# A change to a kernel

A Trainium2 kernel in raw Bass. Each change is traced through the code before it is run; then its result is given, and at the end why.

## The inputs

From the reference program:

~~~python
kernel_name = 'mk_flamingo_gated_d2_seqx_r4_99f862'
~~~

The reference program's inputs, by name, type and shape:

~~~text
x: float32 [4, 512, 512]
ctx_2048: float32 [4, 512, 512]
g_xattn: float32 [2]
g_ffn: float32 [2]
L0_ffn_w_gate: float32 [512, 8]
L0_ffn_wi_0: float32 [8, 512, 256]
L0_ffn_wi_1: float32 [8, 512, 256]
L0_ffn_wo: float32 [8, 256, 512]
L1_xattn_decay: float32 []
L1_xattn_W_in: float32 [512, 512]
L1_xattn_b_in: float32 [512]
L1_xattn_W_out: float32 [512, 512]
L1_xattn_b_out: float32 [512]
L1_xattn_gamma: float32 [512]
L1_xattn_beta: float32 [512]
L1_ffn_Wr: float32 [512, 64]
L1_ffn_router_bias: float32 [64]
L1_ffn_Wg: float32 [64, 512, 128]
L1_ffn_Wu: float32 [64, 512, 128]
L1_ffn_Wd: float32 [64, 128, 512]
L1_ffn_Sg: float32 [2, 512, 512]
L1_ffn_Su: float32 [2, 512, 512]
L1_ffn_Sd: float32 [2, 512, 512]
~~~

## The kernel

This version passes the check below. Parts that the changes do not touch are left out, as marked.

~~~python
from contextlib import ExitStack
import concourse.bass as bass
from concourse import mybir
F32 = mybir.dt.float32
F32R = mybir.dt.float32r
BF16 = mybir.dt.bfloat16
I32 = mybir.dt.int32
U32 = mybir.dt.uint32
ALU = mybir.AluOpType
ACT = mybir.ActivationFunctionType
AX = mybir.AxisListType
P = 128
B, SEQ, D = 4, 512, 512
TILES = B * SEQ // P
TPB = SEQ // P
DB = D // P
HEAD = 64
# ... lines 18 to 32 left out
SUMS = 2
EARLY_ROWS = 1
AT_ONCE = 1
def need(eng, sem, value, alone=0):
    if not isinstance(value, int):
        if alone:
            eng.wait_ge(sem, alone)
        eng.wait_ge(sem, value)
    elif value > 0:
        eng.wait_ge(sem, value)
# ... lines 43 to 46 left out
def valid(*tiles, n=TILES):
    return all(not isinstance(k, int) or 0 <= k < n for k in tiles)
def steps(eng, step, n, ring, lead, tail):
    first, last = max(-(-lead // ring), -(-4 // ring)), (n - lead) // ring
    for i in range(-lead, first * ring):
        step(i, i // ring, i % ring)
    with eng.Fori(first, last) as u:
# ... lines 54 to 57 left out
def build(nc, A, out):
    ctx = ExitStack()
    with ctx:
        def sb(name, shape, dt=F32, c=ctx, side=None):
            return c.enter_context(nc.sbuf_tensor(name, shape, dt, side=side))
        bank = [ctx.enter_context(nc.psum_tensor(f"bank{n}", [P, 512], F32)) for n in range(8)]
        x_sb = sb("x_sb", [P, TILES, D])
        ident = sb("ident", [P, P])
        identb = sb("identb", [P, P], BF16)
        onesb = sb("onesb", [P, P], BF16)
        before = sb("before", [P, P], BF16)
# ... lines 69 to 79 left out
        split_space = sb("split_space", [P, B * D], F32R)
# ... lines 81 to 91 left out
        sums1 = nc.dram_tensor("sums1", (B * SEQ, D), F32, kind="Internal").ap()
        out_rows = out.rearrange("b t d -> (b t) d")
        out_begun = ctx.enter_context(nc.semaphore("out_begun"))
        arena0 = ExitStack()
        later = ExitStack()
        with arena0:
# ... lines 98 to 108 left out
            with held:
                T["zeros"] = sb("zeros", [P, XW], F32, held)
# ... lines 111 to 139 left out
def attention(nc, A, T):
    c = ExitStack()
    with c:
        def sb(name, shape, dt=F32):
            return c.enter_context(nc.sbuf_tensor(name, shape, dt))
        def sem(name):
            return c.enter_context(nc.semaphore(name))
        x_sb, bank = T["x_sb"], T["bank"]
        ident, identb, onesb, before = T["ident"], T["identb"], T["onesb"], T["before"]
        gates, iota_e, base0, rowid = T["gates"], T["iota_e"], T["base0"], T["rowid"]
        w01, wo0, s_w0, s_zero1 = T["w01"], T["wo0"], T["s_w0"], T["s_zero1"]
        zeros, chosen = T["zeros"], T["chosen"]
        kd = T["wout"][:].rearrange("p (s h) d -> p s h d", s=2)
        xn = sb("xn", [P, 2, D])
        q = sb("q", [P, D])
        vT = sb("vT", [P, 2, 4, 3, HEAD])
        negmax = sb("negmax", [P, 2, 8], BF16)
# ... lines 157 to 186 left out
        cnt, ntf, nti = sb("cnt", [P, E0]), T["ntf0"], sb("nti", [P, E0], I32)
        cum = sb("cum", [1, E0])
        texp, tskip, trow = (sb(n, [1, L0_TILES]) for n in ("texp", "tskip", "trow"))
        csum = sb("csum", [P, 1])
        past = sb("past", [1, L0_TILES, E0])
        iota_i = iota_e[0:1, 0:L0_TILES]
        bin_col, woutT = T["bin_col"], T["summary"]
# ... lines 194 to 199 stand in the diff
        v_loaded = [sem("v_loaded_even"), sem("v_loaded_odd")]
        consts_ready, gates_ready = sem("consts_ready"), sem("gates_ready")
        pm_full, pm_read = sem("pm_full"), sem("pm_read")
        k_hi_ready, k_lo_ready, q_ready = sem("k_hi_ready"), sem("k_lo_ready"), sem("q_ready")
        q_hi_ready, q_split, recip_ready = sem("q_hi_ready"), sem("q_split"), sem("recip_ready")
        var_ready, ln2_ready, xn_ready = sem("var_ready"), sem("ln2_ready"), sem("xn_ready")
        ctx_loaded = [sem(f"ctx_loaded_{n}") for n in range(TILES // 4)]
# ... lines 207 to 213 stand in the diff
        slot_ready = sem("slot_ready")
        scattered = T["scattered0"]
        pS, pO, pM, pT = bank[0:2], bank[2:6], bank[6], bank[7]
        x_v = A["x"].rearrange("b (t p) d -> p (b t) d", p=P)
        ctx_at = [T["wout"][:, n, :] for n in range(4)] + [ctx_late[:, n, :] for n in range(TILES - 4)]
        c_v = A["ctx_2048"].rearrange("b (t p) d -> p (b t) d", p=P)
        first_rough = (pM, pO[2], pO[3], pT)
# ... lines 221 to 228 left out
        def load_k(eng, t, slot):
            at = A["ctx_2048"].rearrange("b (g h c) d -> (b g) h c d", h=2, c=HEAD)
            src = at[t] if isinstance(t, int) else at[bass.ds(t, 1)].rearrange("o h c d -> h (o c) d")
            for h in range(2):
                for half_ in range(2):
                    eng.dma_start(kd[half_ * HEAD:half_ * HEAD + HEAD, slot, h, :], src[h]).then_inc(kd_loaded[slot], 16)
# ... lines 235 to 239 left out
        def pad(eng, experts_):
            eng.wait_ge(pad_ready, 1)
            for e in experts_:
                first = eng.value_load(padrow[0:1, e:e + 1], min_val=0, max_val=TAB0_ROWS - P)
                eng.dma_start(T["tab0"][bass.ds(first, P), :], zeros[:, 0:D]).then_inc(T["s_padded"], 16)
        @block.sync
        def _(sp):
# ... lines 247 to 263 left out
            def behind(u):
# ... lines 265 to 269 left out
                for n in range(2):
                    chunk = t1[u * 2 + n] if isinstance(u, int) else \
                        t1[bass.ds(u * 2 + n, 1)].rearrange("o p r d -> p (o r) d")
                    sp.dma_start(chunk, zeros[:].unsqueeze(1).broadcast_to(
                        [P, E1 * CAP1 // (ZERO_CHUNKS * P), XW])).then_inc(s_zero1, 16)
                chunk = sums[u] if isinstance(u, int) else sums[bass.ds(u, 1)].rearrange("o p r d -> p (o r) d")
                sp.dma_start(chunk, zeros[:, 0:D].unsqueeze(1).broadcast_to(
                    [P, B * SEQ // (E0 * P), D])).then_inc(s_zero1, 16)
            with sp.Fori(1, TILES // 2) as u:
                for n in range(2):
                    t = u * 2 + n
                    sp.wait_ge(k_lo_ready, t - 1)
                    load_k(sp, t, n)
                    if n == 0:
                        behind(u)
                    sp.wait_ge(p_used, u * 16 + (n * 8 - 8))
                    load_v(sp, t, n)
            behind(0)
            sp.dma_start(T["tab0"][DUMMY_ROW:, :].rearrange("(r p) d -> p r d", p=P),
                         zeros[:, 0:D].unsqueeze(1).broadcast_to([P, E0, D])).then_inc(s_zero1, 16)
# ... lines 290 to 301 stand in the diff
            sp.dma_start(T["win"][:], A["W_in_turned"].rearrange("(b p) d -> p b d", p=P)).then_inc(T["s_win"], 16)
            pad(sp, range(0, 3))
        @block.gpsimd
        def _(pool):
            nc.gpsimd.memset(ident[:], 0.0)
            nc.gpsimd.memset(onesb[:], 1.0)
            nc.gpsimd.memset(zeros[:], 0.0)
            pool.drain()
            nc.gpsimd.iota(zeros[:, D:D + 1].bitcast(I32), [[0, 1]], base=NO_TOKEN, channel_multiplier=1)
# ... lines 311 to 321 left out
                           allow_small_or_imprecise_dtypes=True)
            nc.gpsimd.iota(rowid[:], [[0, 1]], base=0, channel_multiplier=1, allow_small_or_imprecise_dtypes=True)
            pool.drain()
            nc.gpsimd.affine_select(ident[:], ident[:], [[-1, P]], ALU.not_equal, 1.0, base=0, channel_multiplier=1)
            nc.gpsimd.affine_select(flip[:], flip[:], [[1, P]], ALU.not_equal, 1.0, base=1 - P, channel_multiplier=1)
            nc.gpsimd.affine_select(before[:], onesb[:], [[1, P]], ALU.is_ge, 0.0, base=-1, channel_multiplier=-1)
            pool.drain()
            nc.gpsimd.tensor_copy(identb[:], ident[:])
            pool.drain()
            nc.gpsimd.engine_nop().then_inc(consts_ready, 1)
# ... lines 332 to 338 stand in the diff
                s = k % 2
                pool.wait_ge(q_hi_ready, k + 1)
                for h in range(2):
                    hp, other = (slice(HEAD * n, HEAD * n + HEAD) for n in (h, 1 - h))
                    last = nc.gpsimd.tensor_tensor(q_parts[other, s, h, :], q[hp, :], q_parts[hp, s, h, :], ALU.subtract)
                last.then_inc(q_split, 1)
                pool.drain()
            for i in range(-3, TILES + 3):
                if valid(i - 3):
# ... lines 348 to 352 left out
                if i == TILES + 2:
                    pool.wait_ge(pad_ready, 1)
                    for e in range(6, E0):
                        nc.gpsimd.indirect_dma_start(T["tab0"], bass.IndirectOffsetOnAxis(padrow[:, e:e + 1], 0),
                                                     zeros[:, 0:D], None).then_inc(T["s_padded_too"], 16)
                if valid(i + 2):
                    s = i % 2
                    need(pool, q_split, i + 2)
                    nc.gpsimd.tensor_scalar(q[:], x_sb[:, i + 2, :], ln1[:, s, 0:1], ln1[:, s, 1:2],
                                            ALU.mult, ALU.add).then_inc(q_ready, 1)
                if valid(i + 1):
                    low_half(i + 1, 0)
                if valid(i - 1):
                    pool.wait_ge(po_read, i)
                    for n in range(2):
                        cols_ = slice(n * D // 2, (n + 1) * D // 2)
                        pool.wait_ge(recip_ready, 2 * i + n - 1)
                        last = nc.gpsimd.tensor_tensor(attn[:, cols_], attn[:, cols_], numer[:, cols_], ALU.mult)
                    if i == TILES:
                        last.then_inc(x1_ready, 1)
                    else:
                        pool.drain()
                        nc.gpsimd.tensor_tensor(x_sb[:, i - 1, :], x_sb[:, i - 1, :], attn[:],
                                                ALU.add).then_inc(x1_ready, 1)
                if valid(i + 1):
                    low_half(i + 1, 1)
                if valid(i + 2) and i < 0:
                    pool.drain()
                    low_query(i + 2)
                cols = [n for n, k in enumerate((i - 1, i + 3)) if valid(k)]
                if cols:
                    a, z = cols[0], cols[-1] + 1
                    pool.wait_ge(var_ready, i + 4)
                    nc.gpsimd.tensor_tensor(rstd[:, a:z], ve[:, a:z], power[:, a:z], ALU.pow)
                    pool.drain()
                    for n, ln in ((0, ln2[:, (i - 1) % 2]), (1, ln1[:, (i + 3) % 2])):
                        if n in cols:
                            if n == 0:
                                need(pool, xn_ready, i - 2)
                            nc.gpsimd.tensor_copy(ln[:, 0:1], rstd[:, n:n + 1])
                            last = nc.gpsimd.tensor_scalar(ln[:, 1:2], mv[:, n, 0:1], rstd[:, n:n + 1], -1.0,
                                                           ALU.mult, ALU.mult)
                            if n == 0:
                                last.then_inc(ln2_ready, 1)
                    pool.drain()
                    nc.gpsimd.engine_nop().then_inc(ln_done, 1)
                if valid(i + 2) and i >= 0:
                    low_query(i + 2)
        @block.tensor
        def _(pe):
            pe.wait_ge(consts_ready, 1)
            pe.wait_ge(s_small, SMALL)
            def decay_column():
                pe.wait_ge(crow_ready, 1)
                for j in range(TPB):
                    last = nc.tensor.matmul(pM[:, j:j + 1], crow[0:1, j * P:j * P + P], ones[0:1, 0:1], start=True, stop=True)
# ... lines 409 to 420 left out
            def counts():
                nc.tensor.matmul(pS[0][:, 0:E0], onesb[:], mask[:, (TILES - 1) % 2, :], start=True, stop=False)
                nc.tensor.matmul(pS[0][:, 0:E0], onesb[:], chosen[:, (TILES - 1) % 2, :], start=False,
                                 stop=True).then_inc(cnt_full, 1)
            def weights_sum():
                pe.wait_ge(wsel_ready, 1)
                for j in range(TPB):
                    last = nc.tensor.matmul(pS[1][:, 0:1], ccol[:, 1, j:j + 1].broadcast_to([P, P]), ones[:, 0:1],
# ... lines 429 to 437 left out
                pe.wait_ge(T["ucol_ready"], 1)
                for n in range(EARLY_ROWS):
                    nc.tensor.matmul(T["bank"][6][0:B, :], ucol[:, n, :], T["win"][:, n, :], start=(n == 0), stop=False)
            def positions(i, o):
                need(pe, mask_ready, i - 2)
                nc.tensor.matmul(pT[:, 0:E0], before[:], mask[:, o, :], start=True, stop=False)
                nc.tensor.matmul(pT[:, 0:E0], onesb[:], chosen[:, o, :], start=False,
# ... lines 445 to 465 stand in the diff
                                 probs[:, sb_ % 2, h, :], start=(sb_ == 0), stop=(sb_ == 3)).then_inc(p_used, 1)
            def rough(k, s, m):
                h, t = m // 4, m % 4
                need(pe, pm_read, m + 1 - len(first_rough) if isinstance(k, int) and k == 0 else k * 8 + m)
                nc.tensor.matmul(rough_bank(k, m)[:], q_parts[:, s, h, t * P:t * P + P], k_hi[:, s, h, :],
                                 start=True, stop=True).then_inc(pm_full, 1)
            def step(i, u, odd):
# ... lines 473 to 482 stand in the diff
                    if isinstance(i, int) and (i, b) == (TILES - 1, 1):
                        decay_column()
                    if isinstance(i, int) and (i, b) == (TILES - 1, 3):
                        turned_column()
                    if b > 0 and valid(i + 1):
                        rough(i + 1, o, (None, 1, 3, 5)[b])
                    if b == 1 and valid(i):
# ... lines 490 to 497 stand in the diff
                            rough(i + 1, o, 6)
                    if b == 0 and valid(i - 3):
                        if not late:
                            positions(i, o)
                        if isinstance(i, int) and i == TILES + 2:
                            counts()
                    if valid(i + 1):
# ... lines 505 to 534 left out
        def _(act):
# ... lines 536 to 538 left out
            def step(i, u, odd):
                s, o = odd, 1 - odd
                for b in range(4):
                    if valid(i):
                        for h in range(2):
                            n = b * 2 + h
                            need(act, p_used, i * 8 + (n - 3))
                            need(act, s_full, i * 8 + (n + 1))
                            nc.scalar.activation(probs[:, b % 2, h, :], pS[h][:], ACT.Exp,
                                                 scale=1.0 / HEAD).then_inc(p_ready, 1)
                    if b == 0 and valid(i - 1):
                        need(act, x1_ready, i - 1)
                        need(act, p_used, i * 8)
                        nc.scalar.copy(attn[0:HEAD, :], pO[o * 2][HEAD:P, :])
                        nc.scalar.copy(attn[HEAD:P, :], pO[o * 2 + 1][0:HEAD, :]).then_inc(sums_ready, 1)
                    if b == 1 and valid(i - 1):
                        for h in range(2):
                            hp = slice(HEAD * h, HEAD * h + HEAD)
                            last = nc.scalar.activation(numer[hp, :], pO[o * 2 + h][hp, :], ACT.Copy, scale=gates[hp, 0:1])
                        last.then_inc(po_read, 1)
# ... lines 559 to 571 stand in the diff
                        last.then_inc(k_hi_ready, 1)
                    if b == 3 and valid(i - 1):
                        half_ = u + (odd - 1) // 2
                        need(act, ln2_ready, i, alone=1)
                        need(act, scattered[o], half_ * 32)
                        nc.scalar.activation(xn[:, o, :], row(x_sb, i - 1), ACT.Identity,
                                             scale=ln2[:, o, 0:1], bias=ln2[:, o, 1:2]).then_inc(xn_ready, 1)
            steps(act, step, TILES, 2, 2, 2)
            pad(act, range(3, 4))
            act.wait_ge(ctx_summed, 1)
            nc.scalar.copy(urow[:], pM[0:B, :]).then_inc(urow_ready, 1)
            pad(act, range(4, 5))
            act.wait_ge(uT_full, 1)
            nc.scalar.copy(ucol[:].rearrange("p n b -> p (n b)"), pM[:, 0:DB * B]).then_inc(T["ucol_ready"], 1)
            pad(act, range(5, 6))
# ... lines 587 to 592 stand in the diff
                dve.drain()
                nc.vector.reciprocal(kdec[:], decay[0:1, 2:3])
                dve.drain()
                nc.vector.tensor_tensor_scan(crow[:], kdec[:].broadcast_to([1, SEQ]), invt[:].broadcast_to([1, SEQ]),
                                             0.0, ALU.mult, ALU.add).then_inc(crow_ready, 1)
            def decay_columns():
                dve.wait_ge(col_full, 1)
                nc.vector.tensor_copy(ccol[:, 0, :], pM[:, 0:TPB]).then_inc(col_ready, 1)
                dve.wait_ge(col_full, 2)
                for j in range(TPB):
                    nc.vector.tensor_copy(ccol[:, 1, j:j + 1], pM[:, TPB - 1 - j:TPB - j])
                dve.drain()
                for b in range(B):
                    last = nc.vector.tensor_copy(wsel[:, b, :, b], ccol[:, 1, :])
                last.then_inc(wsel_ready, 1)
# ... lines 608 to 614 stand in the diff
                need(dve, lg_full, k + 1)
                nc.vector.tensor_copy(logits[:], pT[:, 0:E0])
                dve.drain()
                nc.vector.max(m8[:], logits[:])
            def choose(k, s):
                dve.drain()
                nc.vector.max_index(i8[:], m8[:], logits[:])
# ... lines 622 to 641 left out
            def step(i, u, odd):
# ... lines 643 to 645 left out
                cols = [n for n, k in enumerate((i - 1, i + 3)) if valid(k)]
                for m in range(8):
# ... lines 648 to 653 left out
                    if m < 3 and valid(i - 1):
                        dve.drain()
                        need(dve, sums_ready, i)
                        cols_ = (slice(0, D // 2), slice(D // 2, 3 * D // 4), slice(3 * D // 4, D))[m]
# ... lines 658 to 666 left out
                    if m == 4 and cols:
                        a, z = cols[0], cols[-1] + 1
# ... lines 669 to 676 left out
                        for n in cols:
# ... lines 678 to 688 left out
            def tiles_of_experts():
                dve.wait_ge(cnt_full, 1)
                nc.vector.tensor_copy(cnt[:], pS[0][:, 0:E0])
# ... lines 692 to 702 left out
                nc.vector.tensor_tensor(past[:], iota_i.unsqueeze(2).broadcast_to([1, L0_TILES, E0]),
                                        cum[:].unsqueeze(1).broadcast_to([1, L0_TILES, E0]), ALU.is_ge)
# ... lines 705 to 707 left out
                nc.vector.tensor_tensor(past[:], past[:], ntf[0:1, :].unsqueeze(1).broadcast_to([1, L0_TILES, E0]), ALU.mult)
# ... lines 709 to 712 left out
                nc.vector.tensor_tensor(tskip[:], iota_i, tskip[:], ALU.subtract)
# ... lines 714 to 718 left out
            def summed_bias():
                dve.wait_ge(sum_full, 1)
                nc.vector.tensor_copy(csum[:], pS[1][:, 0:1])
                dve.drain()
                dve.wait_ge(s_bias, 32)
# ... lines 724 to 726 left out
def mixture0(nc, A, T):
    c = ExitStack()
    with c:
        def sb(name, shape, dt=F32):
            return c.enter_context(nc.sbuf_tensor(name, shape, dt))
        def sem(name):
            return c.enter_context(nc.semaphore(name))
# ... lines 734 to 762 left out
        def blocks(w, first, n):
            return w[:, bass.ds(first, n), :]
# ... lines 765 to 794 left out
        def _(pool):
# ... lines 796 to 799 left out
            def step(i, u, q):
                e = expert(pool, tinfo, i)
                for m in range(MB):
                    need(pool, dn_hi_ready, i * MB + (m + 1))
                    nc.gpsimd.tensor_tensor(dn_lo[:, m, :], row(wo0, e * MB + m), dn_hi[:, m, :],
                                            ALU.subtract).then_inc(dn_lo_ready, 1)
            steps(pool, step, N, RING, 0, 0)
        @block.tensor
        def _(pe):
            def step(i, u, q):
# ... lines 810 to 820 left out
                def up(half):
                    need(pe, up_lo_ready, 2 * i + (half + 1))
                    for d in range(half * HALF, half * HALF + HALF):
                        for part, (x, w) in enumerate(((x_hi, up_hi), (x_lo, up_hi), (x_hi, up_lo))):
                            last = nc.tensor.matmul(pH[s][:], x[:, s, d, :], w[:, d, :], start=(d == 0 and part == 0),
                                                    stop=(d == DB - 1 and part == 2))
# ... lines 827 to 839 left out
                if valid(i - 1, n=N):
                    need(pe, inT_ready, i)
                    need(pe, y_ready, i - 2)
                    for m in range(MB):
                        need(pe, dn_lo_ready, (i - 1) * MB + (m + 1))
                        for part, (h, w) in enumerate(((in_hi, dn_hi), (in_lo, dn_hi), (in_hi, dn_lo))):
                            last = nc.tensor.matmul(pY[o][:], h[:, o, m, :], w[:, m, :], start=(m == 0 and part == 0),
                                                    stop=(m == MB - 1 and part == 2))
# ... lines 848 to 857 left out
        def _(act):
            act.wait_ge(T["s_w0"], 16 * 3 * E0)
            def first_half(i):
                need(act, half_used, i)
                e = expert(act, tinfo, i)
                nc.scalar.copy(up_hi[:, 0:HALF, :], blocks(w01, e * DB, HALF)).then_inc(up_hi_ready, 1)
                return e
            def second_half(e):
                nc.scalar.copy(up_hi[:, HALF:DB, :], blocks(w01, e * DB + HALF, HALF)).then_inc(up_hi_ready, 1)
            second_half(first_half(0))
            nc.scalar.activation(act_g[0:1, 0:1], ident[0:1, 0:1], ACT.Silu)
            def step(i, u, q):
                s, o = q % 2, 1 - q % 2
                if valid(i + 1, n=N):
                    need(act, xT_full, i + 2)
                    need(act, h_full, i)
                    nc.scalar.copy(x_hi[:, o].rearrange("p d t -> p (d t)"), pX[o][:]).then_inc(x_hi_ready, 1)
# ... lines 875 to 881 left out
                if valid(i, n=N):
                    e = expert(act, tinfo, i)
                    for m in range(MB):
                        need(act, y_full if m == MB - 1 else dn_used, i)
                        nc.scalar.copy(dn_hi[:, m, :], row(wo0, e * MB + m)).then_inc(dn_hi_ready, 1)
                if valid(i - 1, n=N):
                    need(act, y_full, i)
                    need(act, stored[o], (u * (RING // 2) + (q - 1) // 2) * 16)
                    nc.scalar.copy(y[:, o, :], pY[o][:]).then_inc(y_ready, 1)
            steps(act, step, N, RING, 1, 1)
        @block.vector
        def _(dve):
            def split_up(i, e, half):
                at = slice(half * HALF, half * HALF + HALF)
                need(dve, up_hi_ready, 2 * i + (half + 1))
                nc.vector.tensor_tensor(up_lo[:, at, :], blocks(w01, e * DB + half * HALF, HALF), up_hi[:, at, :],
                                        ALU.subtract).then_inc(up_lo_ready, 1)
            def step(i, u, q):
                s, o = q % 2, 1 - q % 2
                if valid(i - 1, n=N):
# ... lines 902 to 906 left out
                    nc.vector.tensor_tensor(in_lo[:, o].rearrange("p m t -> p (m t)"), pI[o][:, 0:M0], hi,
                                            ALU.subtract).then_inc(inT_ready, 1)
                if valid(i + 1, n=N):
                    need(dve, x_hi_ready, i + 2)
                    nc.vector.tensor_tensor(x_lo[:, o].rearrange("p d t -> p (d t)"), pX[o][:],
                                            x_hi[:, o].rearrange("p d t -> p (d t)"), ALU.subtract).then_inc(x_lo_ready, 1)
# ... lines 913 to 925 left out
                if isinstance(i, int) and i == 0:
                    dve.wait_ge(mrow_full, 2)
                    nc.vector.tensor_tensor(mstate[:], pY[1][:, 0:DB * B].rearrange("p (n b) -> p n b", b=B),
                                            bin_col[:].unsqueeze(2).broadcast_to([P, DB, B]), ALU.add)
            def rows_of_results():
# ... lines 931 to 934 left out
                nc.vector.tensor_tensor(ge[:], slots[:].unsqueeze(2).broadcast_to(shape),
                                        base0[:, 1:E0].unsqueeze(1).broadcast_to(shape), ALU.is_ge)
                dve.drain()
                nc.vector.tensor_tensor(ge[:], ge[:], ntf[:, 0:E0 - 1].unsqueeze(1).broadcast_to(shape), ALU.mult)
# ... lines 939 to 950 left out
def middle(nc, A, T):
    c = ExitStack()
    with c:
        def sb(name, shape, dt=F32):
            return c.enter_context(nc.sbuf_tensor(name, shape, dt))
        def sem(name):
            return c.enter_context(nc.semaphore(name))
        x_sb, bank, ident, onesb, before = T["x_sb"], T["bank"], T["ident"], T["onesb"], T["before"]
# ... lines 959 to 990 left out
        woutT, mstate = summary, T["mstate"]
# ... lines 992 to 999 left out
        s_full, srow_ready, rows_full, summary_ready = (sem(n) for n in (
            "s_full", "srow_ready", "summary_rows_full", "summary_ready"))
# ... lines 1002 to 1031 left out
        def halves(g):
            if g == 0:
                return [(h, slice(h * SEQ // 2, (h + 1) * SEQ // 2)) for h in range(2)]
            return [(0, slice(0, SEQ))]
# ... lines 1036 to 1045 left out
        def split_weights(ops, eng, n):
            w, s = SPLITS[n]
            eng.wait_ge(hi_ready, n + 1)
            return ops.tensor_tensor(w_lo[:, NSH - 1 - s, w, :], stage[w][:, s, :], w_hi[:, s, w, :], ALU.subtract)
# ... lines 1050 to 1064 left out
        def _(pool):
# ... lines 1066 to 1093 left out
            def keep_low(n):
                for j in range(TPB):
                    pool.wait_ge(fT_ready, TPB * n + j + 1)
                    cols = slice(j * P, j * P + P)
                    nc.gpsimd.tensor_tensor(flat_lo[:, :, cols], flatTt[:, j], flat_hi[:, :, cols],
                                            ALU.subtract).then_inc(fT_kept, 1)
# ... lines 1100 to 1125 left out
        def _(pe):
            for n in range(DB):
                last = nc.tensor.matmul(pL[0:B, :], mstate[:, n, :], woutT[:, n, :], start=(n == 0), stop=(n == DB - 1))
            last.then_inc(s_full, 1)
            def summary_row(b):
                if b == 0:
                    pe.wait_ge(srow_ready, 1)
                nc.tensor.matmul(row_bank[b][:], ident[0:B, b:b + 1].broadcast_to([B, P]), srow,
# ... lines 1134 to 1166 left out
            def positions(g):
                need(pe, mask_ready, g + 1)
                need(pe, pos_read, g)
                for j in range(TPB):
                    nc.tensor.matmul(places_of(j), before[:], mask[:, j, :], start=True, stop=False)
                    for i in range(j):
                        nc.tensor.matmul(places_of(j), onesb[:], mask[:, i, :], start=False, stop=False)
                    last = nc.tensor.matmul(places_of(j), onesb[:], chosen[:], start=False, stop=True)
# ... lines 1175 to 1191 left out
            def step(g):
                for half, cols in halves(g):
                    for n in range(SharedExperts.CHUNKS):
                        if with_shared(g):
# ... lines 1196 to 1199 left out
                            shared.up(pe, chunk(g, n, half), n, gate, up, cols, fresh=(half == 0 and n < 2), split=split)
                        if g == 0:
                            for run, k in within.get((half, n), ()):
                                if run is with_beta:
# ... lines 1204 to 1231 left out
        def _(act):
# ... lines 1233 to 1236 left out
            def first_part(which):
                for w, s in which:
                    nc.scalar.copy(w_hi[:, s, w, :], stage[w][:, s, :]).then_inc(hi_ready, 1)
# ... lines 1240 to 1246 left out
            def summary_rows(bs):
                for b in bs:
                    act.wait_ge(rows_full, b + 1)
                    nc.scalar.copy(summary[:, b, :], row_bank[b][:]).then_inc(summary_ready, 1)
# ... lines 1251 to 1253 left out
            def turn(g, j):
                need(act, fT_full, g * TPB + (j + 1))
                nc.scalar.copy(flat_hi[:, :, j * P:j * P + P], turned(j)[:].rearrange("p (d t) -> p d t", d=DB))
                nc.scalar.copy(flatTt[:, j].rearrange("p d t -> p (d t)"), turned(j)[:]).then_inc(fT_ready, 1)
            def turn_first(tiles):
                for j in tiles:
                    need(act, fT_full, j + 1)
                    nc.scalar.copy(flat_hi[:, :, j * P:j * P + P],
                                   turned(j)[:].rearrange("p (d t) -> p d t", d=DB)).then_inc(fT_rounded, 1)
                for j in tiles:
                    act.wait_ge(fT_kept, j + 1)
                    nc.scalar.copy(flatTt[:, j].rearrange("p d t -> p (d t)"), turned(j)[:]).then_inc(fT_ready, 1)
# ... lines 1266 to 1282 left out
            def step(g):
                for half, cols in halves(g):
                    for n in range(SharedExperts.CHUNKS):
                        if with_shared(g):
                            shared.gate(act, chunk(g, n, half), n, gate_up(g, n)[0], cols)
# ... lines 1288 to 1307 left out
        def _(dve):
            nc.vector.tensor_tensor(wtmp[:, 0, :], top0[:, :, 1], top0[:, :, 0], ALU.subtract).then_inc(wexp_ready, 1)
# ... lines 1310 to 1320 left out
            dve.wait_ge(s_full, 1)
# ... lines 1322 to 1325 left out
            def choose(g):
                need(dve, lg_full, g * TPB + TPB)
                nc.vector.tensor_tensor(logits[:], pL[:, 0:TPB * E1].rearrange("p (j e) -> p j e", j=TPB),
                                        bias_r[:].unsqueeze(1).broadcast_to([P, TPB, E1]), ALU.add)
# ... lines 1330 to 1335 left out
                nc.vector.tensor_tensor(wt1[:], m8[:, :, 0:TOP1], m8[:, :, 0:1].broadcast_to([P, TPB, TOP1]),
                                        ALU.subtract).then_inc(less_max, 1)
                dve.drain()
            def mark(g):
# ... lines 1340 to 1342 left out
                nc.vector.tensor_tensor(onehot[:].rearrange("p j k e -> p (j k) e"), iota_e[:].unsqueeze(1).broadcast_to(shape),
                                        idxf[:].rearrange("p j k -> p (j k)").unsqueeze(2).broadcast_to(shape), ALU.is_equal)
# ... lines 1345 to 1348 left out
            def find(g):
                need(dve, pos_full, g + 1)
                nc.vector.tensor_tensor(junk[:].rearrange("p (j k) e -> p j k e", j=TPB), onehot[:],
                                        pC[:, 0:TPB * E1].rearrange("p (j e) -> p j e", j=TPB).unsqueeze(2).broadcast_to(
# ... lines 1353 to 1356 left out
            def place(g):
# ... lines 1358 to 1361 left out
                nc.vector.tensor_copy(flat[:, :, D:D + 1].bitcast(I32), tokens[:, g * TPB:g * TPB + TPB].unsqueeze(2))
# ... lines 1363 to 1368 left out
                nc.vector.tensor_tensor(flat[:, :, D + 1 + TOP1:D + 1 + 2 * TOP1], wt1[:],
                                        wsum[:].unsqueeze(2).broadcast_to([P, TPB, TOP1]), ALU.mult)
# ... lines 1371 to 1400 left out
            def attend(g):
                rooted(stat(g, 1))
                nc.vector.tensor_scalar(rstd[:], rstd[:], gates[:, 1:2], None, ALU.mult)
                for j in range(TPB):
                    nc.vector.scalar_tensor_tensor(z[:, j, :], z[:, j, :], mv[:, j, 0:1], gamma[:],
                                                   ALU.subtract, ALU.mult)
# ... lines 1407 to 1413 left out
            def keep(j):
                cols = slice(j * P, j * P + P)
# ... lines 1416 to 1421 left out
                nc.vector.tensor_tensor(flat_lo[:, :, cols], exact, flat_hi[:, :, cols], ALU.subtract).then_inc(fT_kept, 1)
# ... lines 1423 to 1442 left out
            def attend_to(a):
# ... lines 1444 to 1446 left out
                for j in tiles:
                    nc.vector.scalar_tensor_tensor(z[:, j, :], z[:, j, :], mv[:, j, 0:1], gamma[:],
                                                   ALU.subtract, ALU.mult)
# ... lines 1450 to 1468 left out
            def product(g, n, half=0):
                if g == LAST and n == 0:
                    dve.wait_ge(T["out_begun"], 16 * LAST)
# ... lines 1472 to 1585 left out
        def _(sp):
# ... lines 1587 to 1599 left out
            def store(g, ready, value):
                tiles = slice(g * TPB, g * TPB + TPB)
                sp.wait_ge(ready, value)
                sp.dma_start(T["out_rows"].rearrange("(t p) d -> p t d", p=P)[:, tiles, :],
                             x_sb[:, tiles, :]).then_inc(T["out_begun"], 16)
# ... lines 1605 to 1642 left out
def experts(nc, A, T):
    c = ExitStack()
    with c:
        def sb(name, shape, dt=F32):
            return c.enter_context(nc.sbuf_tensor(name, shape, dt))
        def sem(name):
            return c.enter_context(nc.semaphore(name))
# ... lines 1650 to 1665 left out
        split = T["split_space"]
# ... lines 1667 to 1670 left out
        added = [sem(f"m1_added_{n}") for n in range(SUMS)]
# ... lines 1672 to 1675 left out
        back_full, back_read = sem("shared_back_full"), sem("shared_back_read")
        pX, pH, pY, pB = bank[0:2], bank[2:4], bank[4:6], bank[6:8]
        CHUNKS = SharedExperts.CHUNKS
        BACK = 4
        LATE = TPB - AT_ONCE
        late_hidden, FIRST_LATE = T["late_hidden"], (B - 2) * TPB + AT_ONCE
        JOIN = BACK + LATE * CHUNKS + 5
# ... lines 1683 to 1689 stand in the diff
        def entries(e):
            return 16 * (e // SUMS + (1 if e % SUMS and e >= JOIN else 0))
        @block.sync
        def _(sp):
            for e in range(X_EARLY, X_RING - 1):
                load_rows(sp, T, e)
            for e in range(W_EARLY, W_RING - 1):
# ... lines 1697 to 1707 left out
            for s in range(SUMS):
                sp.wait_ge(added[s], entries(E1 + s))
            sp.wait_ge(y_full, E1)
            sp.dma_start(rest[:], T["sums1"].rearrange("(t p) d -> p t d", p=P)[:, TILES - TPB:, :]).then_inc(rest_loaded, 16)
        @block.gpsimd
        def _(pool):
            pool.wait_ge(T["out_begun"], 16 * B)
            for e in range(E1):
                if e == JOIN:
                    pool.wait_ge(back_read, LATE)
                    pool.wait_ge(added[e % SUMS], entries(e) - 16)
                    nc.gpsimd.dma_start(T["out_rows"].rearrange("(t p) d -> p t d", p=P)[:, FIRST_LATE:FIRST_LATE + LATE, :],
                                        x_sb[:, FIRST_LATE:FIRST_LATE + LATE, :],
                                        accum_op=ALU.add).then_inc(added[e % SUMS], 16)
                if e >= SUMS:
                    pool.wait_ge(added[e % SUMS], entries(e))
                pool.wait_ge(y_ready, e + 1)
                nc.gpsimd.indirect_dma_start(
                    tables[e % SUMS], bass.IndirectOffsetOnAxis(token[:, e % META:e % META + 1], 0), y[:, e % RING, :], None,
                    bounds_check=B * SEQ - 1, oob_is_err=False, compute_op=ALU.add).then_inc(added[e % SUMS], 16)
            for s in range(SUMS):
                pool.wait_ge(added[s], entries(E1 + s))
            whole, part = (t.rearrange("(n p r) d -> n p (r d)", n=PARTS, p=P) for t in (T["out_rows"], T["sums1"]))
            for n in range(PARTS - 1):
                nc.gpsimd.dma_start(whole[n], part[n], max_dma_last_dim=2 * 4 * D, accum_op=ALU.add).then_inc(joined, 16)
            pool.wait_ge(back_read, LATE + TPB + 1)
            nc.gpsimd.dma_start(T["out_rows"].rearrange("(t p) d -> p t d", p=P)[:, TILES - TPB:, :], rest[:],
                                accum_op=ALU.add).then_inc(joined, 16)
            pool.wait_ge(joined, 16 * E1 // SUMS + 16 * PARTS)
        @block.tensor
        def _(pe):
            for i in range(-1, E1 + 1):
# ... lines 1740 to 1766 left out
                if valid(i - 1, n=E1):
# ... lines 1768 to 1770 left out
                    for part, (a, w) in enumerate(((h_hi, down_hi), (h_lo, down_hi), (h_hi, down_lo))):
                        last = nc.tensor.matmul(pY[o][:], a[:, o, :], w[:, o, :], start=(part == 0), stop=(part == 2))
                    last.then_inc(y_full, 1)
        @block.scalar
        def _(act):
            for i in range(-1, E1):
                s, o = i % 2, 1 - i % 2
                if i + 1 < E1:
                    act.wait_ge(xT_full, i + 2)
                    need(act, h_full, i)
                    nc.scalar.copy(xT[:, o].rearrange("p d t -> p (d t)"), pX[o][:]).then_inc(xT_ready, 1)
                if valid(i, n=E1):
# ... lines 1783 to 1787 left out
                    nc.scalar.copy(down_hi[:, s, :], slots[i % W_RING][:, 2, :]).then_inc(down_hi_ready, 1)
        @block.vector
        def _(dve):
            for i in range(E1 + 1):
                s, o = i % 2, 1 - i % 2
                if i < E1:
# ... lines 1794 to 1799 left out
                    nc.vector.tensor_tensor(h_lo[:, s, :], h[:, s, :], h_hi[:, s, :], ALU.subtract).then_inc(h_ready, 1)
                    dve.wait_ge(down_hi_ready, i + 1)
                    nc.vector.tensor_tensor(down_lo[:, s, :], slots[i % W_RING][:, 2, :], down_hi[:, s, :],
                                            ALU.subtract).then_inc(down_lo_ready, 1)
# ... lines 1804 to 1810 left out
                if i >= 1:
                    dve.wait_ge(y_full, i)
                    if i > RING:
                        dve.wait_ge(added[(i - 1 - RING) % SUMS], entries(i - 1 - RING + SUMS))
                    m = (i - 1) % META
                    nc.vector.tensor_scalar(y[:, (i - 1) % RING, :], pY[o][:], weight[:, m:m + 1], None,
                                            ALU.mult).then_inc(y_ready, 1)
                if back_at(i - 1) and back_at(i - 1)[1] == CHUNKS - 1:
                    j = back_at(i - 1)[0]
                    dve.wait_ge(back_full, j + 1)
                    if j == 0:
# ... lines 1822 to 1828 stand in the diff
    def __init__(self, nc, T, c, tag):
        self.nc, self.T = nc, T
        n = self.CHUNKS
        self.g = c.enter_context(nc.sbuf_tensor(f"sh_gate_{tag}", [P, 2, SEQ], F32))
        self.up_full, self.g_ready, self.h_ready, self.y_full, self.y_read = (
            c.enter_context(nc.semaphore(f"sh_{s}_{tag}")) for s in ("up_full", "g_ready", "h_ready", "y_full", "y_read"))
    def up(self, pe, c, n, gate, up, cols, fresh, split=None):
        nc, T = self.nc, self.T
# ... lines 1837 to 1841 left out
        for k, out in ((1, up), (0, gate)):
            for part, (w, x) in enumerate(parts):
                if split and k == 0 and part == 2:
                    need(pe, *split)
                for d in range(DB):
                    wc = slice(d * HSH + at, d * HSH + at + P)
                    last = nc.tensor.matmul(out, w[:, k, wc], x[:, d, cols], start=(d == 0 and part == 0),
                                            stop=(d == DB - 1 and part == 2))
        last.then_inc(self.up_full, 1)
    def gate(self, act, c, n, gate, cols):
        need(act, self.up_full, c + 1)
        need(act, self.h_ready, c - 1)
        self.nc.scalar.activation(self.g[:, n % 2, cols], gate, ACT.Silu).then_inc(self.g_ready, 1)
    def product(self, dve, c, n, up, cols, h):
        need(dve, self.g_ready, c + 1)
        self.nc.vector.tensor_tensor(h[:, n, cols], self.g[:, n % 2, cols], up, ALU.mult).then_inc(self.h_ready, 1)
# ... lines 1858 to 1877 left out
def kernel(**inputs):
# ... lines 1879 to 1883 left out
    arrays, A = {}, {}
# ... lines 1885 to 1889 left out
        A[name] = nc.dram_tensor(f"in_{name}", a.shape, mybir.dt.from_np(a.dtype), kind="ExternalInput").ap()
# ... lines 1891 to 1894 left out
    turned = arrays["in_ctx_2048"].reshape(TILES, 2, HEAD, TPB, P).transpose(0, 4, 1, 3, 2)
# ... lines 1896 to 1901 left out
~~~

## The check

Each version is built for the chip and then run in the instruction-level simulator with its race detector on. The run must end, and the outputs must be finite and agree with the reference within bounds. A version can fail by a data race, a semaphore race, a deadlock, NaN or inf, wrong values, a read of memory that it has not written, or a refusal by the build. The simulator fills memory that was never written with NaN and refuses most reads of bytes that still belong to an earlier tile. The race detector takes semaphore waits and drains, with what follows from them, as order. Queue order serves between TensorE's matmuls and transposes, except in the row-tile case below; on another engine it does not order a compute instruction's write after an earlier compute instruction's read, whatever the distance. It also counts as data races, when nothing orders them, two engines on one PSUM bank and 32-partition quadrant, reads included; two matmuls from different row tiles of one tiling mode into one bank and quadrant; and two Pool instructions in which different Q7 cores both read or both write the same 16 partitions, the cores being counted from each operand's start partition. A wait on an engine's compute instruction covers its earlier compute instructions. Most reads of SBUF or PSUM bytes last written under another tensor's name are refused, padding included.

## Change 1, to the kernel above

~~~diff
--- before.py
+++ after.py
@@ -194,6 +194,7 @@
         parts = ExitStack()
         k_hi, k_lo, q_parts = (parts.enter_context(nc.sbuf_tensor(n, [P, 2, 2, D], F32R)) for n in ("k_hi", "k_lo", "q_parts"))
         parts.close()
+        q_neg = T["split_space"][:].rearrange("p (s h d) -> p s h d", s=2, h=2)
         ctx_late = sb("ctx_late", [P, TILES - 4, D])
         s_xA, s_xB, s_small = sem("xA_loaded"), sem("xB_loaded"), sem("small_loaded")
         kd_loaded = [sem("kd_loaded_even"), sem("kd_loaded_odd")]
@@ -207,7 +208,8 @@
         ctx_summed, ln_done = sem("ctx_summed"), sem("ln_done")
         cnt_full, pad_ready, sum_full = sem("cnt_full"), sem("pad_ready"), sem("weights_sum_full")
         s_bias = sem("summary_bias_loaded")
-        s_full, p_ready, p_used, qk_done = sem("s_full"), sem("p_ready"), sem("p_used"), sem("qk_done")
+        s_full, p_ready, p_used = sem("s_full"), sem("p_ready"), sem("p_used")
+        neg_full, neg_ready = sem("neg_full"), sem("neg_ready")
         sums_ready, po_read, x1_ready = sem("sums_ready"), sem("po_read"), sem("x1_ready")
         xnT_full, xnT_ready = sem("xnT_full"), sem("xnT_ready")
         lg_full, mask_ready, pos_full, pos_read = sem("lg_full"), sem("mask_ready"), sem("pos_full"), sem("pos_read")
@@ -290,12 +292,12 @@
             def load_context(n):
                 for t in range(4 * n, 4 * n + 4):
                     sp.dma_start(ctx_at[t], c_v[:, t, :]).then_inc(ctx_loaded[n], 16)
-            sp.dma_start(woutT[:], A["W_out_turned"].rearrange("(b p) d -> p b d", p=P)).then_inc(s_bias, 16)
             sp.dma_start(bin_col[:], A["L1_xattn_b_in"].rearrange("(b p) -> p b", p=P),
                          allow_slow_non_contiguous=True).then_inc(s_bias, 16)
             sp.wait_ge(k_lo_ready, TILES)
             load_context(0)
-            sp.wait_ge(qk_done, TILES)
+            sp.wait_ge(s_full, 8 * TILES)
+            sp.dma_start(woutT[:], A["W_out_turned"].rearrange("(b p) d -> p b d", p=P)).then_inc(s_bias, 16)
             for n in range(1, 4):
                 load_context(n)
             sp.wait_ge(p_used, 8 * TILES)
@@ -332,7 +334,8 @@
             def low_half(k, h):
                 s = k % 2
                 pool.wait_ge(k_hi_ready, k + 1)
-                last = nc.gpsimd.tensor_tensor(k_lo[:, s, h, :], kd[:, s, h, :], k_hi[:, s, h, :], ALU.subtract)
+                hp = slice(HEAD * h, HEAD * h + HEAD)
+                last = nc.gpsimd.tensor_tensor(k_lo[hp, s, h, :], kd[hp, s, h, :], k_hi[hp, s, h, :], ALU.subtract)
                 if h:
                     last.then_inc(k_lo_ready, 1)
             def low_query(k):
@@ -445,21 +448,22 @@
                                  stop=True).then_inc(pos_full, 1)
             def scores(i, s, sb_):
                 for h in range(2):
-                    need(pe, p_ready, i * 8 + (sb_ * 2 + h - 1))
-                    for part in (k_hi, k_lo):
-                        last = nc.tensor.matmul(pS[h][:], part[:, s, h, sb_ * P:sb_ * P + P], q_parts[:, s, h, :],
-                                                start=(part is k_hi), stop=False)
-                if sb_ == 3:
-                    last.then_inc(qk_done, 1)
-                if sb_ == 0:
-                    need(pe, pm_read, i * 8 + 8)
-                for h in range(2):
-                    for t in range(4):
-                        m = h * 4 + t
-                        last = nc.tensor.matmul(pS[h][:, t * P:t * P + P],
-                                                negmax[:, s, m:m + 1].broadcast_to([P, P]), identb[:],
-                                                start=False, stop=(t == 3))
-                    last.then_inc(s_full, 1)
+                    if sb_ == 0:
+                        need(pe, neg_ready, i * 2 + (h + 1))
+                    else:
+                        need(pe, p_ready, i * 8 + (sb_ * 2 + h - 1))
+                    cols = slice(sb_ * P, sb_ * P + P)
+                    nc.tensor.matmul(pS[h][:], k_hi[:, s, h, cols], q_parts[:, s, h, :], start=True, stop=False)
+                    nc.tensor.matmul(pS[h][:], k_lo[:, s, h, cols], q_neg[:, s, h, :], start=False,
+                                     stop=True).then_inc(s_full, 1)
+            def maxima(i, s, h):
+                need(pe, p_ready, i * 8 + (h - 1))
+                need(pe, pm_read, i * 8 + (4 * h + 4))
+                for t in range(4):
+                    m = h * 4 + t
+                    last = nc.tensor.matmul(pS[h][:, t * P:t * P + P], negmax[:, s, m:m + 1].broadcast_to([P, P]), identb[:],
+                                            start=True, stop=True)
+                last.then_inc(neg_full, 1)
             def values(k, s, sb_, h):
                 need(pe, p_ready, k * 8 + (sb_ * 2 + h + 1))
                 nc.tensor.matmul(pO[s * 2 + h][:], vT[:, s, sb_, h:h + 2, :].rearrange("p a c -> p (a c)"),
@@ -473,10 +477,9 @@
                 s, o = odd, 1 - odd
                 if valid(i):
                     need(pe, q_split, i + 1)
-                    need(pe, k_lo_ready, i + 1)
                 late = isinstance(i, int) and i >= TILES
                 for b in range(4):
-                    if valid(i):
+                    if valid(i) and b > 0:
                         scores(i, s, b)
                     if late and b == 0 and valid(i - 3):
                         positions(i, o)
@@ -490,8 +493,13 @@
                         need(pe, po_read, i - 1)
                         pe.wait_ge(v_loaded[s], u * 32 + 32)
                     for h in range(2):
+                        if b == 0 and valid(i):
+                            maxima(i, s, h)
                         if b == 0 and valid(i - 1):
                             values(i - 1, o, 3, h)
+                        if b == 0 and h == 1 and valid(i):
+                            need(pe, k_lo_ready, i + 1)
+                            scores(i, s, 0)
                         if b > 0 and valid(i):
                             values(i, s, b - 1, h)
                         if b == 3 and h == 0 and valid(i + 1):
@@ -559,13 +567,24 @@
                     if b == 0 and valid(i - 2):
                         need(act, xnT_full, i - 1)
                         nc.scalar.copy(xnT[:].rearrange("p d t -> p (d t)"), pT[:]).then_inc(xnT_ready, 1)
+                    if b == 1 and valid(i + 1):
+                        need(act, s_full, i * 8)
+                        for h in range(2):
+                            hp = slice(HEAD * h, HEAD * h + HEAD)
+                            nc.scalar.copy(q_neg[hp, o, h, :], q_parts[hp, o, h, :])
                     if b == 3 and valid(i + 2):
-                        need(act, qk_done, i + 1)
+                        need(act, s_full, i * 8 + 8)
                         need(act, q_ready, i + 3)
                         for h in range(2):
                             hp = slice(HEAD * h, HEAD * h + HEAD)
                             last = nc.scalar.copy(q_parts[hp, s, h, :], q[hp, :])
                         last.then_inc(q_hi_ready, 1)
+                    if b == 3 and valid(i + 1):
+                        for h in range(2):
+                            other = slice(HEAD * (1 - h), HEAD * (1 - h) + HEAD)
+                            need(act, neg_full, i * 2 + (h + 3))
+                            nc.scalar.copy(q_neg[other, o, h, :], pS[h][other, :]).then_inc(neg_ready, 1)
+                    if b == 3 and valid(i + 2):
                         need(act, kd_loaded[s], 64 * u + 128)
                         for h in range(2):
                             last = nc.scalar.copy(k_hi[:, s, h, :], kd[:, s, h, :])
@@ -587,6 +606,13 @@
         @block.vector
         def _(dve):
             dve.wait_ge(consts_ready, 1)
+            for h in range(2):
+                other = slice(HEAD * (1 - h), HEAD * (1 - h) + HEAD)
+                nc.vector.tensor_copy(k_lo[other, :, h, :], zeros[other, 0:D].unsqueeze(1).broadcast_to([HEAD, 2, D]))
+            dve.drain()
+            for h in range(2):
+                first = slice(HEAD * (1 - h), HEAD * (1 - h) + 1)
+                nc.vector.tensor_copy(k_lo[first, :, h, :], onesb[first, 0:1].unsqueeze(2).broadcast_to([1, 2, D]))
             def state_weights():
                 dve.wait_ge(gates_ready, 1)
                 nc.vector.tensor_scalar(decay[0:1, 2:3], decay[0:1, 1:2], 1.0, None, ALU.add)
@@ -608,7 +634,7 @@
             def rough_max(k, s, m):
                 need(dve, pm_full, k * 8 + (m + 1))
                 if m == 0:
-                    need(dve, s_full, k * 8 - 8)
+                    need(dve, neg_full, k * 2 - 2)
                 nc.vector.tensor_reduce(negmax[:, s, m:m + 1], rough_bank(k, m)[:], AX.X, ALU.max,
                                         negate=True).then_inc(pm_read, 1)
             def largest(k):
@@ -1683,7 +1709,7 @@
         PARTS = 4
         tables = T["sums1"], T["out_rows"]
         rest = T["summary"]
-        rest_loaded, joined = sem("rest_loaded"), added[0]
+        rest_loaded, joined = T["out_begun"], added[0]
         block = c.enter_context(nc.Block(no_gpsimd_drain=True))
         def back_at(i):
             return divmod(i - BACK, CHUNKS) if 0 <= i - BACK < (LATE + TPB) * CHUNKS else None
@@ -1822,7 +1848,7 @@
                         dve.wait_ge(T["out_begun"], 16 * B)
                     nc.vector.tensor_scalar(x_sb[:, FIRST_LATE + j, :], pB[j % 2][:], T["gates"][:, 3:4], None,
                                             ALU.mult).then_inc(back_read, 1)
-            dve.wait_ge(rest_loaded, 16)
+            dve.wait_ge(rest_loaded, 16 * B + 16)
             nc.vector.tensor_tensor(rest[:], rest[:], x_sb[:, TILES - TPB:, :], ALU.add).then_inc(back_read, 1)
 class SharedExperts:
     CHUNKS = NSH * HSH // P
~~~

### Trace

1. The diff in order.
   - `q_neg` is a new view of `split_space` as [P,2,2,512] F32R.
   - `qk_done` goes; `neg_full` and `neg_ready` arrive.
   - On sync, the `woutT` load moves behind `s_full >= 8*TILES`, which replaces the `qk_done` wait.
   - On Pool, `low_half` is narrowed from 128 partitions to `hp` (0:64 for h=0, 64:128 for h=1).
   - On PE, `scores` becomes two matmuls per half and `maxima` builds the negated maxima in pS; `k_lo_ready` is waited later.
   - On ACT, there are copies into `q_neg` from `q_parts` and from pS.
   - On DVE, `k_lo`'s other halves are set to 0, with one row of 1; `rough_max` waits `neg_full`.
   - In experts, `rest_loaded` becomes `out_begun`, with target 16*B+16.

2. Is the algebra the same? For h=0, `k_lo[0:64]` holds the low part of k, `k_lo[64]` holds 1 and `k_lo[65:128]` hold 0. `q_neg[0:64]` holds the high part of q and `q_neg[64:128]` holds pS[0][64:128]. `maxima` multiplies a broadcast negmax column by the identity, so every row of pS holds negmax[n] at column t*128+n. The product is k_lo·q_hi + negmax. Only k_lo·q_lo is dropped, a second-order term. The values hold.

3. Are the `k_lo` constants written before they are read, under that name? DVE writes them right after `consts_ready`, which follows Pool's memsets of `zeros` and `onesb`. Zeros and ones are separated by `dve.drain()`. PE reads `k_lo` in `scores(0,0,0)`, after `maxima(0,0,h)` waited `pm_read` 4 and 8. DVE raises those later, and a wait covers its earlier instructions. Shapes: [64,512] to [64,2,512], and [1,1,1] to [1,2,512]. The write is ordered and defined; Pool writes the complementary partitions.

4. Is `q_neg` safe on reuse? ACT step i, b=1, waits `s_full >= 8i`, so all scores of tile i-1, the last user of slot o, are finished. At b=3 ACT waits `neg_full >= 2i+3+h`, then copies pS[h] and raises `neg_ready`. Scores of tile i+1 wait `neg_ready >= 2(i+1)+h+1 = 2i+3+h`. For i=-1 this is 1 and 2; for i=14 it is 31 and 32. The counts agree, and the first-half copy is earlier on ACT and so covered. Both halves are written before PE reads.

5. Do the engines wait on each other in a ring? For tile i+1, `maxima` h=0 waits `p_ready >= 8i+7` and h=1 waits 8i+8, both given by ACT before b=3 of step i. `pm_read` 8(i+1)+4 and +8 come from rough products that PE issued in step i. ACT's q copy waits `s_full >= 8i+8`, the end of step i's scores. PE then needs `k_lo_ready >= i+2`, from a k_hi copy of tile i+1 that ACT made a step earlier. No ring shows in the printed lines.

6. PSUM bank sharing: `maxima` overwrites pS[h] only after the exp that read it. `scores` b=0 overwrites pS[h] after `neg_ready`, so after ACT's read. With h=0 `neg_ready` odd counts suffice, since ACT raises it in order. No bank conflict arises here.

7. Removed `qk_done` waits: sync loads `ctx_late`, which lies over k_hi, k_lo and q_parts. `s_full >= 128` comes after the last score matmul, and ACT's reads of q_parts for tile 15 precede its `neg_ready`, on which that tile's first score matmuls waited. Closed by the new wait.

8. Now `low_half` on Pool. `nc.gpsimd.tensor_tensor(k_lo[hp, s, h, :], kd[hp, s, h, :], k_hi[hp, s, h, :], ALU.subtract)` for h=1 has every operand starting at partition 64. The check counts Q7 cores from each operand's start, so core 0 takes 64-79 and core 3 takes 112-127. A full 128-partition Pool instruction has cores 4-7 on those partitions. Is there an order between the two kinds?

9. First trip where it matters, i=-1: `tensor_scalar(q[:], x_sb[:, 1, :], ...)` runs on 128 partitions, with cores 4-7 reading and writing 64-127. Then `low_half(0, 0)` and `low_half(0, 1)` follow. Between them stands only `pool.wait_ge(k_hi_ready, 1)`. No `pool.drain()` comes before `low_half(0, 1)`; the one for `i < 0` comes after it.

10. Could that wait order them through ACT? ACT's k_hi copy of tile 0 happens in its step -2, behind `need(act, q_ready, 1)`. The `tensor_scalar` in question raises `q_ready` to 2, so `k_hi_ready` 1 does not cover it. Nothing else closes the gap: cores 4-7 of the `tensor_scalar` and cores 0-3 of the half subtraction both read, and both write, partitions 64-127.

11. Middle trip, i=5: after its drain, `tensor_tensor(x_sb[:, 4, :], ..., ALU.add).then_inc(x1_ready, 1)` runs on 128 partitions. Then `low_half(6, 1)` waits only `k_hi_ready >= 7`, already met in `low_half(6, 0)`. After it comes `var_ready`, then the full-height `rstd` pow, with no drain printed between. The same clash therefore recurs every tile. The Trainium skill's GPSIMD page says consecutive Pool instructions are no barrier between the Q7 cores. By contrast, `low_query`, which also takes operands from partition 64, is enclosed by drains before and after. The old `low_half` used all 128 partitions, so its cores matched its neighbours'.

12. Experts hunk: the four stores raise `out_begun` to 64, and Pool and DVE wait 16*B before the rest load, which comes after all sums. The last wait, 80, needs all five. Ordered.

13. Weighing: data, counts, slots and reuse hold. The half-height Pool subtraction at partition 64 is unordered against full-height Pool neighbours from the first tile on, and it does not depend on the schedule. The forecast is a data race between Q7 cores; the one uncertainty is how narrowly the detector compares the partitions.

Verdict before the run: it fails with a data race (chance of passing: 19 in 100).

### Result

The version failed with a data race.

~~~text
RaceCondition: Single-core race (core 0)
READ(q_parts) without proper synchronization with prior op WRITE(q_parts) which is Activation instruction #3, but this READ is only synchronized with Activation instructions through #0.
Prior Instruction I-1678 : ACT TensorCopy wait:S[q_ready]>=1 out=[dt.float32r@q_parts_set:[[2048, 64], [1, 512]]] in=[dt.float32@q_set:[[512, 64], [1, 512]]] 
Current Instruction I-1683 : ACT TensorCopy out=[dt.float32r@split_space_set:[[2048, 64], [1, 512]]] in=[dt.float32r@q_parts_set:[[2048, 64], [1, 512]]] 
~~~

## Trying a fix

The message sets two ACT copies against each other. I-1678 waits `q_ready` >= 1 and writes `q_parts`: it is in ACT step -2, b=3, for tile 0. I-1683 reads `q_parts` into `split_space`: it is the new `q_neg` copy in step -1, b=1. That step waits only `s_full` for `i * 8`, which is negative and emits nothing. ACT queue order does not complete the write first, so the added copy set the fault off. The repair must supply a wait at that read: `q_hi_ready` >= i + 2, raised by the second copy of tile i+1 and covering the first. One wait there serves every trip, whereas a drain would hold unrelated work. No other printed ACT copy shows this slip; step 11's separate Pool clash at `low_half` needs drains around its upper half.

~~~diff
--- before.py
+++ after.py
@@ -336,7 +336,10 @@
                 pool.wait_ge(k_hi_ready, k + 1)
                 hp = slice(HEAD * h, HEAD * h + HEAD)
+                if h:
+                    pool.drain()
                 last = nc.gpsimd.tensor_tensor(k_lo[hp, s, h, :], kd[hp, s, h, :], k_hi[hp, s, h, :], ALU.subtract)
                 if h:
                     last.then_inc(k_lo_ready, 1)
+                    pool.drain()
             def low_query(k):
                 s = k % 2
@@ -570,4 +573,5 @@
                     if b == 1 and valid(i + 1):
                         need(act, s_full, i * 8)
+                        need(act, q_hi_ready, i + 2)
                         for h in range(2):
                             hp = slice(HEAD * h, HEAD * h + HEAD)
~~~

Tile i+1 makes `q_hi_ready` i+2, one step before the read, so the wait names an earlier ACT instruction and cannot deadlock; the next increment is issued after the wait. The drains separate Pool's upper-half subtraction from full-height neighbours; lower-half cores already match them. No semaphore or space is added. The remaining risk is another fault behind the first one, in the moved `woutT` load or in left-out lines. A pass is more likely than not. Chance of passing: 75 in 100.

The patched version passed the check.

The run confirms that `need(act, q_hi_ready, i + 2)` removes the reported race; that is a real order, so the patch cures that fault. The version was not run on a chip. The drains in `low_half` were tested only together with the wait, so whether the check needed them is not proven. At i=-1 the closing one doubles the `pool.drain()` before `low_query`.

## Why change 1 failed

The deciding rule is the check's: on ACT only waits or drains, with what follows from them, order a read after an earlier write. Before the change no printed ACT line read `q_parts`. Its printed readers stood on Pool and PE: `low_query` waits `q_hi_ready`, the score matmuls wait `q_split`, and the wait of the `rough` matmuls is not among the printed lines.

Chip: unclear. The Trainium skill's VectorE page reports stale same-engine reads, including a ScalarE accumulator output used as the next op's scale, and says that one intervening DVE op removes it. Here other ACT copies stand between.

The trace in hindsight. The trace reached the outcome by a wrong cause: it blamed Pool, while the message blames ACT reading its own `q_parts`. Step 4 counted only the reuse and completion of `q_neg` and never tested the source of the first-half copy. Step 13's "data, counts, slots and reuse hold" is false: at i=-1 the `s_full` threshold is -8, so that wait orders nothing. Step 5's "both given by ACT before b=3 of step i" is false as well: the exponentials n=6 and n=7, which raise `p_ready` to 8i+7 and 8i+8, stand inside b=3. They come ahead of its `neg_full` wait, so they close no ring.

Steps 8 to 11 name a second fault, which follows from the check's core map: with cores counted from the operand's start, different cores both read, and both write, partitions 64-127. No run reported it: the first stopped at the ACT race, and the patched version already has drains on both sides of the upper half.

To carry over. When a change adds an instruction on ACT, or on any engine but TensorE, that reads what an earlier instruction of the same engine wrote, find the wait or drain that covers that write. If it is a `need`, evaluate its threshold on the first trips, where a value of zero or less means no wait at all.
